# A change to a kernel

A Trainium2 kernel in Tile for eight cores. Each change is traced through the code before it is run; then its result is given, and at the end why.

## The inputs

From the reference program:

~~~python
kernel_name = 'mk_decoder_preln_d1_seqx_r4_0e44dd'
~~~

The reference program's inputs, by name, type and shape, before any split over the cores:

~~~text
x: bfloat16 [4, 512, 256]
ctx_768: bfloat16 [4, 512, 192]
L0_attn_Wq: bfloat16 [256, 256]
L0_attn_Wk: bfloat16 [256, 256]
L0_attn_Wv: bfloat16 [256, 256]
L0_attn_Wo: bfloat16 [256, 256]
L0_attn_bo: bfloat16 [256]
L0_xattn_Wq: bfloat16 [256, 256]
L0_xattn_bq: bfloat16 [256]
L0_xattn_Wkv: bfloat16 [192, 512]
L0_xattn_bkv: bfloat16 [512]
L0_xattn_Wo: bfloat16 [256, 256]
L0_xattn_bo: bfloat16 [256]
L0_ffn_gate_weight: bfloat16 [8, 256]
L0_ffn_ln_gamma: bfloat16 [256]
L0_ffn_ln_beta: bfloat16 [256]
L0_ffn_wi: bfloat16 [8, 256, 1024]
L0_ffn_wo: bfloat16 [8, 1024, 256]
L0_ffn_conf_w1: bfloat16 [128, 256]
L0_ffn_conf_b1: bfloat16 [128]
L0_ffn_conf_w2: bfloat16 [1, 128]
L0_ffn_conf_b2: bfloat16 [1]
L0_ffn_comp_w: bfloat16 [1, 256]
L0_ffn_comp_b: bfloat16 [1]
~~~

## The kernel

This version passes the check below. Parts that the changes do not touch are left out, as marked.

~~~python
import numpy as np
import ml_dtypes
import concourse.bass as bass
import concourse.tile as tile
from concourse import mybir
BF = mybir.dt.bfloat16
F32 = mybir.dt.float32
F16 = mybir.dt.float16
I32 = mybir.dt.int32
U32 = mybir.dt.uint32
ALU = mybir.AluOpType
ACTF = mybir.ActivationFunctionType
AX = mybir.AxisListType
NH = 16
EPS = 1e-5
NB = 11
# ... lines 17 to 22 left out
def host_tables():
# ... lines 24 to 32 left out
    tk = np.zeros((128, 2, 2, 256))
# ... lines 34 to 36 left out
    th, mb = [], []
    for h in range(2):
        tq = np.zeros((128, 2, 2, 128))
        mbh = np.zeros((128, 2, 512))
        for u in range(2):
            pq = 2 * (128 * u + i) + h
            ang = f[:, None] * pq[None, :]
            tq[:, u, 0], tq[:, u, 1] = np.cos(ang), np.sin(ang) * sgn[:, None]
# ... lines 45 to 51 stand in the diff
    mh = (d[:, None] // 16 == np.arange(8)[None, :]).astype(np.float32)
    e8 = np.tile(np.arange(8)[None, :], (128, 1))
    tc0 = np.concatenate(
        [np.eye(128), tri, np.ones((128, 128)), mh, 8.0 - e8, np.tile(np.arange(160)[None, :], (128, 1))], axis=1
    ).astype(bf)
    tk = tk.reshape(128, 2, 512).transpose(1, 0, 2).astype(bf)
    coef = np.zeros((8, 128, 16), np.float32)
# ... lines 59 to 63 left out
def kernel(tc, ins, outs):
# ... lines 65 to 76 left out
    ):
        cache = {}
        def t(name, shape, dt=BF):
            if name not in cache:
                cache[name] = sb.tile(shape, dt, name=name)
            return cache[name]
        def psc(shape=(128, 1024), dt=F32):
            return ps.tile(list(shape), dt, name="sc", tag="sc")
        def pm(shape, dt=F32):
            return ps.tile(shape, dt, name="m", tag="m")
        def po(shape, dt=F32):
            return ps.tile(shape, dt, name="o", tag="o")
        xs = t("xs", [128, 2, 2, 256])
        xv = ins["x"][0].rearrange("(u j two) d -> j u (two d)", u=2, two=2)
        nc.sync.dma_start(out=xs[:, 0].rearrange("p a d -> p (a d)"), in_=xv[:, 0])
        wqkv = t("wqkv", [128, 3, 2, 256])
# ... lines 93 to 117 stand in the diff
        nc.vector.memset(cx[:, :, 192:256], 0.0)
        nc.vector.memset(wkv[64:128, 1, :], 0.0)
        nc.sync.dma_start(out=cx[:, :, 0:192], in_=ins["ctx_768"][0].rearrange("(k p) d -> p k d", p=128))
# ... lines 121 to 123 left out
        for i, n in enumerate(["L0_attn_Wo", "L0_xattn_Wq", "L0_xattn_Wo"]):
            nc.sync.dma_start(out=w3[:, i], in_=ins[n][:, :].rearrange("(k p) d -> p k d", p=128))
        bob = t("bob", [128, 2, 256])
        xo = t("xo", [128, 2, 256])
# ... lines 128 to 150 left out
        epsb = t("epsb", [128, 2], F32)
# ... lines 152 to 158 left out
        Ph = [t(f"Ph{u}", [128, 2, 8, 128]) for u in range(2)]
        V = t("V", [128, 4, NH, 17])
        V2 = t("V2", [128, 4, NH, 17])
# ... lines 162 to 164 left out
        wsw = t("wsw", [128, 2, 2, 256])
        mhf = t("mhf", [128, 8], F32)
        def swap_weights(i, cp_):
            s4 = wqkv[:, i].rearrange("p k (a two) -> p k a two", two=2)
            d4 = wsw[:, i].rearrange("p k (a two) -> p k a two", two=2)
            cp_(d4[:, :, :, 0], s4[:, :, :, 1])
            cp_(d4[:, :, :, 1], s4[:, :, :, 0])
        def ln_stats(srcs, nm):
            n = len(srcs)
            st = t("st" + nm, [128, n, 6], F32)
            mv = t("mv" + nm, [128, n, 2], F32)
            for i, s in enumerate(srcs):
                nc.vector.bn_stats(out=st[:, i], in_=s)
                nc.vector.bn_aggr(out=mv[:, i], in_=st[:, i])
            rs = t("rs" + nm, [128, n], F32)
            nc.scalar.activation(rs[:], mv[:, :, 1], ACTF.Ln, bias=epsb[:, 0:1])
            nc.scalar.activation(rs[:], rs[:], ACTF.Exp, scale=-0.5)
            return mv, rs
        def mask8(eng, dst, src, hs=range(8)):
            h0, h1 = hs[0], hs[-1] + 1
# ... lines 185 to 193 left out
            for h in hs:
                if eng == "s":
                    nc.scalar.activation(dst[:, h], src, ACTF.Copy, scale=mhf[:, h : h + 1])
                else:
                    nc.gpsimd.tensor_scalar(
                        out=dst[:, h], in0=src, scalar1=mhf[:, h : h + 1], scalar2=1.0, op0=ALU.mult, op1=ALU.mult
                    )
        xnT = t("xnT", [128, 2, 4, 2, 64])
        QTm = t("QTm", [128, 2, 2, 8, 128])
# ... lines 203 to 339 stand in the diff
            for hd in range(NH):
                ct, h = hd // 8, hd % 8
                sp = pm([128, 512])
                if a == 0:
                    nc.tensor.matmul(sp[:], lhsT=QTm[:, u, ct, h, :], rhs=KT[:, ct, :], start=True, stop=True)
                else:
                    nc.tensor.matmul(sp[:], lhsT=Q2m[:, u, ct, h, :], rhs=K2T[:, ct, :], start=True, stop=True)
# ... lines 347 to 354 left out
                pp = xnT[:, 0].rearrange("p a b j -> p (a b j)")
                nc.scalar.activation(pp, ss[:], ACTF.Exp, scale=0.25, bias=mx[:])
                tp = pm([128, 4, 128], BF)
                for kt in range(4):
                    nc.tensor.transpose(tp[:, kt], pp[:, kt * 128 : (kt + 1) * 128], ident)
                pT = xnT[:, 1].rearrange("p a b j -> p a (b j)")
                nc.vector.tensor_copy(pT, tp[:])
# ... lines 362 to 380 stand in the diff
            nc.vector.tensor_tensor(out=res_out, in0=yp[:], in1=res_in, op=ALU.add)
        x2 = t("x2", [128, 2, 256], F32)
        x2b = t("x2b", [128, 2, 256], F32)
        x3 = t("x3", [128, 2, 256], F32)
# ... lines 385 to 402 stand in the diff
                    nc.tensor.matmul(
                        qp[:, ct], lhsT=w3[:, 1, k, ct * 128 : (ct + 1) * 128], rhs=xT[:, k], start=(k == 0), stop=(k == 1)
                    )
            q2 = wk.tile([128, 2, 128], BF, name="q2")
            for ct in range(2):
# ... lines 408 to 414 left out
        def ln34(u):
            st = t(f"st3{u}", [128, 6], F32)
            mv = t(f"mv3{u}", [128, 2], F32)
            nc.vector.bn_stats(out=st[:], in_=x3[:, u])
            nc.vector.bn_aggr(out=mv[:], in_=st[:])
            rs = t(f"rs3{u}", [128, 4], F32)
            nc.scalar.activation(rs[:, 0:1], mv[:, 1:2], ACTF.Ln, scale=1.0 + EPS, bias=epsb[:, 1:2])
# ... lines 422 to 432 stand in the diff
            )
            nc.gpsimd.tensor_tensor(out=resid[:, u], in0=x3[:, u], in1=xr[:], op=ALU.add)
        gwg = t("gwg", [128, 2, 8])
        gwb = t("gwb", [128, 2, 8])
# ... lines 437 to 452 stand in the diff
            nc.vector.tensor_reduce(out=m[:, 0:1], in_=lp[:], axis=AX.X, op=ALU.max)
            v = t(f"gv{u}", [128, 8], F32)
            nc.vector.scalar_tensor_tensor(out=v[:], in0=lp[:], scalar=m[:, 0:1], in1=w8, op0=ALU.is_equal, op1=ALU.mult)
            mv = t(f"gmv{u}", [128, 1], F32)
            nc.vector.tensor_reduce(out=mv[:], in_=v[:], axis=AX.X, op=ALU.max)
# ... lines 458 to 465 stand in the diff
            nc.vector.reciprocal(th[:, 1], th[:, 1])
            sm = t(f"sm{u}", [128, 1], F32)
            nc.vector.scalar_tensor_tensor(
                out=th[:, 0], in0=th[:, 0], scalar=1.0, in1=th[:, 1], op0=ALU.add, op1=ALU.mult, accum_out=sm[:]
            )
            nc.vector.reciprocal(wgt[:, u : u + 1], sm[:])
        def route(u):
            oh = ohc[:, 8 * u : 8 * u + 8]
            rk = pm([128, 2, 8])
            nc.tensor.matmul(rk[:, 0], lhsT=tri, rhs=oh, start=True, stop=True)
            nc.tensor.matmul(rk[:, 1], lhsT=ones, rhs=oh, start=True, stop=True)
            P = t(f"Pm{u}", [128, 384])
# ... lines 478 to 491 left out
        def gather(u, P, s0, s1, XT):
            gp = pm([128, 2, s1 - s0])
            for k in range(2):
                nc.tensor.matmul(gp[:, k], lhsT=z[:, u, k * 128 : (k + 1) * 128], rhs=P[:, s0:s1], start=True, stop=True)
            n = s1 - s0
            for a0 in range(0, n, 128):
                a1 = min(n, a0 + 128)
                for k in range(2):
                    nc.vector.tensor_scalar(
                        out=XT[:, k, s0 + a0 : s0 + a1],
                        in0=gp[:, k, a0:a1],
                        scalar1=colT[:, k : k + 1],
                        scalar2=colT[:, 2 + k : 3 + k],
                        op0=ALU.mult,
                        op1=ALU.add,
# ... lines 507 to 521 stand in the diff
                nc.vector.tensor_scalar(
# ... lines 523 to 535 stand in the diff
            nc.vector.tensor_scalar(out=P[:, 256:384], in0=iotaX, scalar1=r[:, 3:4], scalar2=None, op0=ALU.is_equal)
        def flat(ap, pat):
            return ap.rearrange(pat)
        alias = {
            (0, 0): flat(Q2m[:, 0], "p a h q -> p (a h q)"),
            (0, 1): flat(Q2m[:, 1], "p a h q -> p (a h q)"),
# ... lines 542 to 552 left out
        def spare_weights(u):
            xidi = t(f"xidi{u}", [128, 3], I32)
            for k in range(3):
                s = spare(u, 0, k)
                if u == 0:
                    ev = nc.values_load(xidi[0:1, k : k + 1], engines=(mybir.EngineType.SP,), min_val=0, max_val=7)
                    nc.sync.dma_start(out=wix[:, k], in_=wi[:, bass.ds(ev, 1)].rearrange("p o k i -> p (o k) i"))
                else:
                    ev = nc.values_load(xidi[0:1, k : k + 1], engines=(mybir.EngineType.DVE,), min_val=0, max_val=7)
                    for h in range(2):
                        nc.vector.tensor_copy(s[h], wi[:, bass.ds(ev, 1), h].rearrange("p o i -> p (o i)"))
            for k in range(3):
                s = spare(u, 1, k)
                ev = nc.values_load(xidi[0:1, k : k + 1], engines=(mybir.EngineType.Pool,), min_val=0, max_val=7)
                for h in range(2):
                    nc.gpsimd.tensor_copy(s[h], wo[:, bass.ds(ev, 1), 4 * h : 4 * h + 4].rearrange("p o i d -> p (o i d)"))
        def w_up(u, b, k, i):
            if b < 8:
                return wi[:, b, k, i * 128 : (i + 1) * 128]
            return spare(u, 0, b - 8)[k][:, i * 128 : (i + 1) * 128]
        def w_down(u, b, i):
# ... lines 574 to 633 stand in the diff
            nc.vector.tensor_scalar(out=lt[:], in0=rflat, scalar1=1e25, scalar2=None, op0=ALU.is_lt)
            sf = t("sf", [128, 64], F32)
            cnt = t("cnt", [128, 1], F32)
            nc.vector.scalar_tensor_tensor(
                out=sf[:], in0=rflat, scalar=1e-30, in1=lt[:], op0=ALU.is_gt, op1=ALU.mult, accum_out=cnt[:]
            )
            nc.vector.tensor_copy(ohc[:, 16:17], cnt[:])
# ... lines 641 to 645 left out
        def exchange_onehots():
            with tc.collective(replica_groups=ALLC, shared_outs=[ohall[:]], sems=1) as cc:
                (recv,) = cc.sems
                cc.remote_dma_broadcast_einops(ohall[:], ohc[:], remote_sem=recv, repeat="R p f -> S p R f")
                cc.wait_inc(recv, 16, acquire=[ohall[:]])
        def capacity():
# ... lines 652 to 660 left out
            for u in range(2):
# ... lines 662 to 665 left out
                for i, (l, r) in enumerate(seq):
                    nc.tensor.matmul(rg[:, u], lhsT=l, rhs=r, start=(i == 0), stop=(i == len(seq) - 1))
            for u in range(2):
                kk = wk.tile([128, 8], F32, name="kk")
                nc.vector.tensor_scalar(out=kk[:], in0=rg[:, u], scalar1=511.5, scalar2=None, op0=ALU.is_lt)
# ... lines 671 to 677 stand in the diff
                nc.tensor.matmul(cp[:], lhsT=PT[:, g], rhs=Y[:, g], start=(g == 0), stop=(g == 2))
            nc.vector.scalar_tensor_tensor(
                out=fin[:, u], in0=cp[:], scalar=keep[:, u : u + 1], in1=resid[:, u], op0=ALU.mult, op1=ALU.add
            )
        def output(u):
            with tc.collective(replica_groups=ALLC, shared_outs=[every[u]], sems=1) as cc:
                (recv,) = cc.sems
                cc.remote_dma_broadcast_einops(every[u], fin[:, u], remote_sem=recv, repeat="R p f -> S p R f")
                cc.wait_inc(recv, 16, acquire=[every[u]])
            ev_ = every[u].rearrange("p (b two) d -> p b two d", two=2)
            if u == 0:
                nc.sync.dma_start(out=ov[u], in_=ev_)
# ... lines 690 to 740 stand in the diff
                nc.gpsimd.tensor_copy(bvb[:, k], colT[:, 24 + k : 25 + k].to_broadcast([128, 128]))
            bp = pm([128, 256])
            for k in range(2):
                nc.tensor.matmul(bp[:], lhsT=bvb[:, k], rhs=w3[:, 2, k], start=(k == 0), stop=(k == 1))
            nc.vector.tensor_tensor(out=bo2[:], in0=bp[:], in1=bob[:, 1], op=ALU.add)
        def gate_setup():
            for k in range(2):
                nc.gpsimd.tensor_scalar(
                    out=gwg[:, k], in0=colT[:, 8 + 8 * k : 16 + 8 * k], scalar1=colT[:, k : k + 1], scalar2=1.0, op0=ALU.mult, op1=ALU.mult
# ... lines 750 to 776 stand in the diff
        tot = t("tot", [1, 1], F32)
        nc.vector.tensor_reduce(out=tot[:], in_=pc[0:1, :], axis=AX.X, op=ALU.add)
        flag = t("flag", [1, 1], I32)
        nc.vector.tensor_copy(flag[:], tot[:])
        rv = nc.values_load(flag[0:1, 0:1], min_val=0, max_val=65536)
        with tc.If(rv < 65536):
# ... lines 783 to 794 stand in the diff
~~~

## The check

Each version is built for the chip and then run in the instruction-level simulator with its race detector on. The run must end, and the outputs must be finite and agree with the reference within bounds. A version can fail by a data race, a semaphore race, a deadlock, NaN or inf, wrong values, a read of memory that it has not written, or a refusal by the build. The simulator fills memory that was never written with NaN and refuses most reads of bytes that still belong to an earlier tile. Tile gives a tile its slot at its first write; tiles of one tag take their slots in the order in which the code first writes them, while other ready work may be reordered; a deadlock over slots is found when the kernel is built. The race detector takes semaphore waits and drains, with what follows from them, as order. Queue order serves between TensorE's matmuls and transposes, except in the row-tile case below; on another engine it does not order a compute instruction's write after an earlier compute instruction's read, whatever the distance. It also counts as data races, when nothing orders them, two engines on one PSUM bank and 32-partition quadrant, reads included; two matmuls from different row tiles of one tiling mode into one bank and quadrant; and two Pool instructions in which different Q7 cores both read or both write the same 16 partitions, the cores being counted from each operand's start partition. A wait on an engine's compute instruction covers its earlier compute instructions. Most reads of SBUF or PSUM bytes last written under another tensor's name are refused, padding included.

## Change 1, to the kernel above

~~~diff
--- before.py
+++ after.py
@@ -45,7 +45,9 @@
             mbh[:, u] = np.where(posk[None, :] <= pq[:, None], 0.0, -1e30)
         md = (posk[0:128, None] <= (2 * j64 + h)[None, :]).astype(np.float32)
         trip = (2 * i[:, None] + 1 - h < 2 * i[None, :] + h).astype(np.float32)
-        th.append(np.concatenate([tq.reshape(128, 512), md, trip], axis=1))
+        sel = np.zeros((128, 2, 128))
+        sel[:, h] = np.eye(128)
+        th.append(np.concatenate([sel.reshape(128, 256), tq.reshape(128, 512), md, trip], axis=1))
         mb.append(mbh)
     th = np.stack(th).astype(bf)
     tri = (i[:, None] < i[None, :]).astype(np.float32)
@@ -93,25 +95,23 @@
         wq_v = [ins[n][:, :].rearrange("(k p) d -> p k d", p=128) for n in ["L0_attn_Wq", "L0_attn_Wk", "L0_attn_Wv"]]
         c0 = t("c0", [128, 560])
         nc.scalar.dma_start(out=c0[:], in_=tc0_d[:, :])
-        nc.sync.dma_start(out=wqkv[:, 0], in_=wq_v[0])
-        nc.scalar.dma_start(out=wqkv[:, 1], in_=wq_v[1])
+        nc.scalar.dma_start(out=wqkv[:, 0], in_=wq_v[0])
         nc.scalar.preload_act_table_set("natural_log_exp_and_others")
-        with tc.high_priority():
-            pidp = nc.tensor.partition_id()
-            hp_ = nc.tensor.snap(pidp % 2)
         pid = nc.sync.partition_id()
         hh = nc.sync.snap(pid % 2)
         ident, tri, ones = c0[:, 0:128], c0[:, 128:256], c0[:, 256:384]
         mh, w8 = c0[:, 384:392], c0[:, 392:400]
         iota32, iotaX = c0[:, 400:432], c0[:, 432:560]
-        ch = t("ch", [128, 704])
+        ch = t("ch", [128, 960])
         nc.sync.dma_start(out=ch[:], in_=th_d[bass.ds(hh, 1)].rearrange("o p w -> (o p) w"))
-        tabq = ch[:, 0:512].rearrange("p (u s q) -> p u s q", u=2, s=2)
-        mdiag, trip = ch[:, 512:576], ch[:, 576:704]
+        sel = ch[:, 0:256].rearrange("p (i j) -> p i j", i=2)
+        tabq = ch[:, 256:768].rearrange("p (u s q) -> p u s q", u=2, s=2)
+        mdiag, trip = ch[:, 768:832], ch[:, 832:960]
         tabk = t("tabk", [128, 2, 2, 256])
+        nc.sync.dma_start(out=wqkv[:, 1], in_=wq_v[1])
+        nc.sync.dma_start(out=xs[:, 1].rearrange("p a d -> p (a d)"), in_=xv[:, 1])
         nc.sync.dma_start(out=tabk[:, 0].rearrange("p s q -> p (s q)"), in_=tk_d[0])
         nc.sync.dma_start(out=wqkv[:, 2], in_=wq_v[2])
-        nc.sync.dma_start(out=xs[:, 1].rearrange("p a d -> p (a d)"), in_=xv[:, 1])
         nc.sync.dma_start(out=tabk[:, 1].rearrange("p s q -> p (s q)"), in_=tk_d[1])
         cx = t("cx", [128, 4, 256])
         wkv = t("wkv", [128, 2, 512])
@@ -203,137 +203,167 @@
         Q2m = t("Q2m", [128, 2, 2, 8, 128])
         KT = t("KT", [128, 2, 512])
         K2T = t("K2T", [128, 2, 512])
-        def stage1q(u):
-            if u == 0:
-                nc.gpsimd.tensor_copy(mhf[:], mh)
-                swap_weights(0, nc.gpsimd.tensor_copy)
-                swap_weights(1, nc.gpsimd.tensor_copy)
-            xn = wk.tile([128, 2, 256], BF, name="xn")
+        xq = t("xq", [128, 2, 2, 128])
+        xn = t("xn", [128, 2, 2, 256])
+        qr = t("qr", [128, 2, 2, 128])
+        def s1_stats(u):
+            st = t(f"st1{u}", [128, 2, 6], F32)
+            mv = t(f"mv1{u}", [128, 2, 2], F32)
             for i in range(2):
-                mv1, rs1 = ln_stats([xs[:, u, i]], f"1{u}{i}")
+                nc.vector.bn_stats(out=st[:, i], in_=xs[:, u, i])
+            for i in range(2):
+                nc.vector.bn_aggr(out=mv[:, i], in_=st[:, i])
+            rs = t(f"rs1{u}", [128, 2], F32)
+            nc.scalar.activation(rs[:], mv[:, :, 1], ACTF.Ln, bias=epsb[:, 0:1])
+            nc.scalar.activation(rs[:], rs[:], ACTF.Exp, scale=-0.5)
+            return mv, rs
+        def s1_norm(u, mv, rs):
+            for i in range(2):
                 nc.vector.tensor_scalar(
-                    out=xn[:, i], in0=xs[:, u, i], scalar1=mv1[:, 0, 0:1], scalar2=rs1[:, 0:1], op0=ALU.subtract, op1=ALU.mult
+                    out=xn[:, u, i], in0=xs[:, u, i], scalar1=mv[:, i, 0:1], scalar2=rs[:, i : i + 1], op0=ALU.subtract, op1=ALU.mult
                 )
+        def s1_transpose(u):
+            sp = po([128, 2, 128])
+            for k in range(2):
+                for i in range(2):
+                    nc.tensor.matmul(sp[:, k], lhsT=xn[:, u, i, k * 128 : (k + 1) * 128], rhs=sel[:, i], start=(i == 0), stop=(i == 1))
+            nc.scalar.copy(xq[:, u], sp[:])
+            for i in range(2):
                 pt = pm([128, 2, 128], BF)
                 for k in range(2):
-                    nc.tensor.transpose(pt[:, k], xn[:, i, k * 128 : (k + 1) * 128], ident)
-                ev = nc.vector.tensor_copy if (u, i) == (0, 1) else nc.scalar.copy
-                ev(xnT[:, :, 2 * u : 2 * u + 2, i, :], pt[:].rearrange("p k (a j) -> p k a j", a=2))
-            qp = pm([128, 2, 2, 128])
+                    nc.tensor.transpose(pt[:, k], xn[:, u, i, k * 128 : (k + 1) * 128], ident)
+                nc.scalar.copy(xnT[:, :, 2 * u : 2 * u + 2, i, :], pt[:].rearrange("p k (a j) -> p k a j", a=2))
+        def s1_qproj(u):
+            qp = po([128, 2, 2, 128])
             for ct in range(2):
                 for s in range(2):
                     w = wqkv[:, 0] if s == 0 else wsw[:, 0]
                     for k in range(2):
                         nc.tensor.matmul(
-                            qp[:, ct, s],
-                            lhsT=w[:, k, ct * 128 : (ct + 1) * 128],
-                            rhs=xnT[:, k, 2 * u : 2 * u + 2, bass.ds(hp_, 1), :],
-                            start=(k == 0),
-                            stop=(k == 1),
+                            qp[:, ct, s], lhsT=w[:, k, ct * 128 : (ct + 1) * 128], rhs=xq[:, u, k], start=(k == 0), stop=(k == 1)
                         )
+            return qp
+        def s1_qrope(u, qp):
             tq = wk.tile([128, 2, 2, 128], BF, name="tq")
             nc.vector.tensor_tensor(
                 out=tq[:], in0=qp[:], in1=tabq[:, u, None].to_broadcast([128, 2, 2, 128]), op=ALU.mult
             )
-            qr = wk.tile([128, 2, 128], BF, name="qr")
-            nc.vector.tensor_tensor(out=qr[:], in0=tq[:, :, 0], in1=tq[:, :, 1], op=ALU.add)
-            if u == 0:
-                mask8("s", QTm[:, u, 0], qr[:, 0], range(5, 8))
-                mask8("v", QTm[:, u, 0], qr[:, 0], range(0, 5))
-                mask8("g", QTm[:, u, 1], qr[:, 1], range(4, 8))
-                mask8("v", QTm[:, u, 1], qr[:, 1], range(0, 4))
-            else:
-                mask8("v", QTm[:, u, 0], qr[:, 0])
-                mask8("g", QTm[:, u, 1], qr[:, 1])
-        def stage1kv(u):
-            for ct in range(2):
-                kp = pm([128, 2, 256])
-                for s in range(2):
-                    w = wqkv[:, 1] if s == 0 else wsw[:, 1]
-                    for k in range(2):
-                        nc.tensor.matmul(
-                            kp[:, s],
-                            lhsT=w[:, k, ct * 128 : (ct + 1) * 128],
-                            rhs=xnT[:, k, 2 * u : 2 * u + 2],
-                            start=(k == 0),
-                            stop=(k == 1),
-                        )
-                tk = wk.tile([128, 2, 256], BF, name="tk")
-                nc.vector.tensor_tensor(out=tk[:], in0=kp[:], in1=tabk[:, u], op=ALU.mult)
-                nc.vector.tensor_tensor(out=KT[:, ct, 256 * u : 256 * u + 256], in0=tk[:, 0], in1=tk[:, 1], op=ALU.add)
+            nc.vector.tensor_tensor(out=qr[:, u], in0=tq[:, :, 0], in1=tq[:, :, 1], op=ALU.add)
+        def s1_kproj(u, ct, kp):
+            for s in range(2):
+                w = wqkv[:, 1] if s == 0 else wsw[:, 1]
+                for k in range(2):
+                    nc.tensor.matmul(
+                        kp[:, s],
+                        lhsT=w[:, k, ct * 128 : (ct + 1) * 128],
+                        rhs=xnT[:, k, 2 * u : 2 * u + 2],
+                        start=(k == 0),
+                        stop=(k == 1),
+                    )
+        def s1_krope(u, ct, kp):
+            tk = wk.tile([128, 2, 256], BF, name="tk")
+            nc.vector.tensor_tensor(out=tk[:], in0=kp, in1=tabk[:, u], op=ALU.mult)
+            nc.vector.tensor_tensor(out=KT[:, ct, 256 * u : 256 * u + 256], in0=tk[:, 0], in1=tk[:, 1], op=ALU.add)
+        def s1_v(u):
             vp = pm([128, 2, 256])
             for j in range(2):
-                kt = 2 * u + j
                 for k in range(2):
-                    nc.tensor.matmul(
-                        vp[:, j], lhsT=xnT[:, k, kt], rhs=wqkv[:, 2, k], start=(k == 0), stop=(k == 1)
-                    )
+                    nc.tensor.matmul(vp[:, j], lhsT=xnT[:, k, 2 * u + j], rhs=wqkv[:, 2, k], start=(k == 0), stop=(k == 1))
             nc.scalar.copy(V[:, 2 * u : 2 * u + 2, :, 0:16], vp[:].rearrange("p j (h d) -> p j h d", d=16))
+        def g_kv1():
+            ks = [pm([128, 2, 256])]
+            s1_kproj(1, 0, ks[0])
+            yield
+            s1_krope(1, 0, ks[0][:])
+            ks.append(pm([128, 2, 256]))
+            s1_kproj(1, 1, ks[1])
+            yield
+            s1_krope(1, 1, ks[1][:])
+            s1_v(1)
         Pb = t("Pb", [128, 4, 8, 128])
         pcount = [0]
         rcs = t("rcs", [128, 2, 2, NH], F32)
-        def attn_fast(a, u):
-            O = po([128, NH, 17])
-            Vt = V if a == 0 else V2
+        def make_chunks(a, u):
             if a == 0:
                 kts = [[0]] if u == 0 else [[0, 1], [2]]
-                chunks = [[(ct, kt, 0)] for g in kts for ct in range(2) for kt in g]
-                chunks.append([(0, 2 * u + 1, 64), (1, 2 * u + 1, 64)])
+                cs = [[(ct, kt, 0)] for g in kts for ct in range(2) for kt in g]
+                cs.append([(0, 2 * u + 1, 64), (1, 2 * u + 1, 64)])
             else:
-                chunks = [[(ct, kt, 0)] for ct in range(2) for kt in range(4)]
-            state = {"first": True, "n": 0}
-            total = sum(len(c) for c in chunks) * 8
-            def scores(ch_):
-                sc = psc()
-                n = 0
-                for ct, kt, q0 in ch_:
-                    w = 128 - q0
-                    ks = slice(kt * 128, (kt + 1) * 128)
-                    K, Q = (KT, QTm) if a == 0 else (K2T, Q2m)
-                    hw = 512 // w
-                    for h0 in range(0, 8, hw):
-                        hn = min(8, hw)
-                        nc.tensor.matmul(
-                            sc[:, n : n + hn * w], lhsT=K[:, ct, ks], rhs=Q[:, u, ct, h0 : h0 + hn, q0:128], start=True, stop=True
-                        )
-                        n += hn * w
-                return sc
-            def expo(ch_, sc):
-                if ch_[0][2] == 0:
-                    P = Pb[:, pcount[0] % 4]
-                    pcount[0] += 1
-                    nc.scalar.activation(P.rearrange("p h q -> p (h q)"), sc[:], ACTF.Exp, scale=0.25)
-                    if a == 0 and ch_[0][1] == 2 * u:
-                        v = P[:, :, 0:64]
-                        nc.vector.tensor_tensor(
-                            out=v, in0=v, in1=mdiag[:, None, :].to_broadcast([128, 8, 64]), op=ALU.mult
-                        )
-                    return [P]
-                P = Ph[u]
-                v = P[:].rearrange("p c h q -> p (c h) q")[:, :, 64:128]
-                nc.scalar.activation(v, sc[:].rearrange("p (c q) -> p c q", q=64), ACTF.Exp, scale=0.25)
-                nc.vector.tensor_tensor(out=v, in0=v, in1=mdiag[:, None, :].to_broadcast([128, 16, 64]), op=ALU.mult)
-                return [P[:, 0], P[:, 1]]
-            def pv(ch_, Ps):
-                for (ct, kt, q0), P in zip(ch_, Ps):
-                    for h in range(8):
-                        state["n"] += 1
-                        nc.tensor.matmul(
-                            O[:, ct * 8 + h, :],
-                            lhsT=P[:, h, :],
-                            rhs=Vt[:, kt, ct * 8 + h, :],
-                            start=state["first"],
-                            stop=state["n"] == total,
-                            skip_group_check=True,
-                        )
-                        state["first"] = False
+                cs = [[(ct, kt, 0)] for ct in range(2) for kt in range(4)]
+            ph = {"a": a, "u": u, "total": sum(len(c) for c in cs) * 8, "n": 0, "O": None}
+            return [(ph, c, i == len(cs) - 1) for i, c in enumerate(cs)]
+        def scores(chunk):
+            ph, c, _ = chunk
+            a, u = ph["a"], ph["u"]
+            sc = psc()
+            n = 0
+            for ct, kt, q0 in c:
+                w = 128 - q0
+                K, Q = (KT, QTm) if a == 0 else (K2T, Q2m)
+                hw = 512 // w
+                for h0 in range(0, 8, hw):
+                    hn = min(8, hw)
+                    nc.tensor.matmul(
+                        sc[:, n : n + hn * w],
+                        lhsT=K[:, ct, kt * 128 : (kt + 1) * 128],
+                        rhs=Q[:, u, ct, h0 : h0 + hn, q0:128],
+                        start=True,
+                        stop=True,
+                    )
+                    n += hn * w
+            return sc
+        def expo(chunk, sc):
+            ph, c, _ = chunk
+            u = ph["u"]
+            if c[0][2] == 0:
+                P = Pb[:, pcount[0] % 4]
+                pcount[0] += 1
+                nc.scalar.activation(P.rearrange("p h q -> p (h q)"), sc[:], ACTF.Exp, scale=0.25)
+                return [P], (P[:, :, 0:64] if ph["a"] == 0 and c[0][1] == 2 * u else None)
+            P = Ph[u]
+            v = P[:].rearrange("p c h q -> p (c h) q")[:, :, 64:128]
+            nc.scalar.activation(v, sc[:].rearrange("p (c q) -> p c q", q=64), ACTF.Exp, scale=0.25)
+            return [P[:, 0], P[:, 1]], v
+        def cut(v):
+            if v is not None:
+                n = v.shape[1]
+                nc.vector.tensor_tensor(out=v, in0=v, in1=mdiag[:, None, :].to_broadcast([128, n, 64]), op=ALU.mult)
+        def pv(chunk, Ps):
+            ph, c, _ = chunk
+            if ph["O"] is None:
+                ph["O"] = po([128, NH, 17])
+            Vt = V if ph["a"] == 0 else V2
+            for (ct, kt, q0), P in zip(c, Ps):
+                for h in range(8):
+                    ph["n"] += 1
+                    nc.tensor.matmul(
+                        ph["O"][:, ct * 8 + h, :],
+                        lhsT=P[:, h, :],
+                        rhs=Vt[:, kt, ct * 8 + h, :],
+                        start=ph["n"] == 1,
+                        stop=ph["n"] == ph["total"],
+                        skip_group_check=True,
+                    )
+        def attention(chunks, sides):
+            active, pending = [], []
             scs = [scores(chunks[0]), scores(chunks[1])]
             for i, c in enumerate(chunks):
-                Ps = expo(c, scs[i])
+                Ps, v = expo(c, scs[i])
+                active += [f() for f in sides.get(i, [])]
+                active = [g for g in active if next(g, StopIteration) is not StopIteration]
                 if i + 2 < len(chunks):
                     scs.append(scores(chunks[i + 2]))
-                pv(c, Ps)
-            return O
+                cut(v)
+                pending.append((c, Ps))
+                keep_last = v is not None and not c[2]
+                while len(pending) > (1 if keep_last else 0):
+                    pv(*pending.pop(0))
+            for g in active:
+                for _ in g:
+                    pass
+        def run(g):
+            for _ in g:
+                pass
         def attn_slow(a, u, mbt):
             O = po([128, NH, 17])
             Vt = V if a == 0 else V2
@@ -362,19 +392,22 @@
                 for kt in range(4):
                     nc.tensor.matmul(O[:, hd, :], lhsT=pT[:, kt], rhs=Vt[:, kt, hd, :], start=(kt == 0), stop=(kt == 3))
             return O
-        def normalise(a, u, O, wo_i, res_in, res_out):
+        def g_norm(a, u, getO, wo_i, res_in, res_out):
+            O = getO()
             rc = rcs[:, a, u]
             nc.vector.reciprocal(rc, O[:, :, 16])
             cxh = wk.tile([128, NH, 16], BF, name="cxh")
             nc.vector.tensor_tensor(
                 out=cxh[:], in0=O[:, :, 0:16], in1=rc[:, :, None].to_broadcast([128, NH, 16]), op=ALU.mult
             )
+            yield
             pt = pm([128, 2, 128], BF)
             cf2 = cxh[:].rearrange("p h d -> p (h d)")
             for k in range(2):
                 nc.tensor.transpose(pt[:, k], cf2[:, k * 128 : (k + 1) * 128], ident)
             cT = wk.tile([128, 2, 128], BF, name="cT")
             nc.vector.tensor_copy(cT[:], pt[:])
+            yield
             yp = pm([128, 256])
             for k in range(2):
                 nc.tensor.matmul(yp[:], lhsT=cT[:, k], rhs=w3[:, wo_i, k], start=(k == 0), stop=(k == 1))
@@ -385,18 +418,21 @@
         xb = t("xb", [128, 2, 256], F32)
         colT = t("colT", [128, 26], F32)
         bo2 = t("bo2", [128, 256], F32)
-        def q2_proj(u):
+        def g_q2(u):
             mv, rs = ln_stats([x2[:, u]], f"2{u}")
+            yield
             xn2 = wk.tile([128, 256], BF, name="xn2")
             nc.vector.tensor_scalar(
                 out=xn2[:], in0=x2[:, u], scalar1=mv[:, 0, 0:1], scalar2=rs[:, 0:1], op0=ALU.subtract, op1=ALU.mult
             )
             nc.gpsimd.tensor_tensor(out=x2b[:, u], in0=x2[:, u], in1=bo2[:], op=ALU.add)
+            yield
             pt = pm([128, 2, 128], BF)
             for k in range(2):
                 nc.tensor.transpose(pt[:, k], xn2[:, k * 128 : (k + 1) * 128], ident)
             xT = wk.tile([128, 2, 128], BF, name="xT")
             nc.vector.tensor_copy(xT[:], pt[:])
+            yield
             qp = pm([128, 2, 128])
             for ct in range(2):
                 for k in range(2):
@@ -422,11 +458,13 @@
             nc.scalar.activation(rs[:, 1:2], rs[:, 0:1], ACTF.Exp, scale=-0.5)
             nc.scalar.activation(rs[:, 2:3], mv[:, 1:2], ACTF.Ln, bias=epsb[:, 0:1])
             last = nc.scalar.activation(rs[:, 3:4], rs[:, 2:3], ACTF.Exp, scale=-0.5)
+            yield
             nc.vector.tensor_scalar(
                 out=z[:, u], in0=x3[:, u], scalar1=mv[:, 0:1], scalar2=rs[:, 1:2], op0=ALU.subtract, op1=ALU.mult
             )
             return mv, rs, last
-        def residual(u, mv, rs):
+        def residual(u):
+            mv, rs = fr[u][0:2]
             xr = wk.tile([128, 256], F32, name="xr", bufs=1)
             nc.vector.tensor_scalar(
                 out=xr[:], in0=x3[:, u], scalar1=mv[:, 0:1], scalar2=rs[:, 3:4], op0=ALU.subtract, op1=ALU.mult
@@ -437,16 +475,18 @@
         bbc = t("bbc", [128, 2, 128])
         ohc = t("ohc", [128, 17])
         wgt = t("wgt", [128, 2], F32)
-        def gating(u):
+        def g_gating(u):
             oh = ohc[:, 8 * u : 8 * u + 8]
-            lp = pm([128, 8])
-            for k in range(2):
-                nc.tensor.matmul(lp[:], lhsT=bbc[:, k], rhs=gwb[:, k], start=(k == 0), stop=False)
+            yield
             pt = pm([128, 2, 128], BF)
             for k in range(2):
                 nc.tensor.transpose(pt[:, k], z[:, u, k * 128 : (k + 1) * 128], ident)
             zT = wk.tile([128, 2, 128], BF, name="zT")
             nc.vector.tensor_copy(zT[:], pt[:])
+            yield
+            lp = pm([128, 8])
+            for k in range(2):
+                nc.tensor.matmul(lp[:], lhsT=bbc[:, k], rhs=gwb[:, k], start=(k == 0), stop=False)
             for k in range(2):
                 nc.tensor.matmul(lp[:], lhsT=zT[:, k], rhs=gwg[:, k], start=False, stop=(k == 1))
             m = t(f"gm{u}", [128, 2], F32)
@@ -458,8 +498,10 @@
             nc.vector.tensor_scalar(out=oh, in0=v[:], scalar1=mv[:, 0:1], scalar2=None, op0=ALU.is_equal)
             lg = t(f"lg{u}", [128, 8], F32)
             nc.vector.tensor_scalar(out=lg[:], in0=lp[:], scalar1=m[:, 0:1], scalar2=None, op0=ALU.subtract)
-            return lg
-        def weight(u, lg):
+            lgs[u] = lg
+        lgs = {}
+        def weight(u):
+            lg = lgs[u]
             th = t(f"th{u}", [128, 2, 8], F32)
             nc.scalar.activation(th[:, 0], lg[:], ACTF.Tanh, scale=0.5)
             nc.gpsimd.tensor_scalar(out=th[:, 1], in0=th[:, 0], scalar1=-1.0, scalar2=1.0, op0=ALU.mult, op1=ALU.add)
@@ -507,15 +549,18 @@
                     )
         zer = t("zer", [128, 8], F32)
         nc.gpsimd.memset(zer[:], 0.0)
-        def extras(u, rk, r, P):
+        def g_extras(u, rk, r, P):
             oh = ohc[:, 8 * u : 8 * u + 8]
             xe = t(f"xe{u}", [128, 4, 8], F32)
             nE = xe[:, 3]
             nc.vector.tensor_copy(nE, rk[:, 1])
+            nc.vector.tensor_scalar(out=r[:, 2:3], in0=r[:, 0:1], scalar1=31.5, scalar2=-1000.0, op0=ALU.is_lt, op1=ALU.mult)
             nc.vector.tensor_scalar(out=xe[:, 0], in0=nE, scalar1=32.5, scalar2=None, op0=ALU.is_gt)
+            yield
             nc.vector.scalar_tensor_tensor(out=xe[:, 0], in0=nE, scalar=64.5, in1=xe[:, 0], op0=ALU.is_gt, op1=ALU.add)
             nc.vector.scalar_tensor_tensor(out=xe[:, 0], in0=nE, scalar=96.5, in1=xe[:, 0], op0=ALU.is_gt, op1=ALU.add)
             nc.vector.tensor_tensor_scan(out=xe[:, 1], data0=xe[:, 0], data1=zer[:], initial=0.0, op0=ALU.add, op1=ALU.add)
+            yield
             xid = t(f"xid{u}", [128, 4], F32)
             tmp8 = t(f"tmp8{u}", [128, 3, 8], F32)
             for k in range(3):
@@ -523,13 +568,13 @@
                     out=tmp8[:, k], in0=xe[:, 1], scalar1=float(k) + 0.5, scalar2=None, op0=ALU.is_lt, op1=ALU.add, accum_out=xid[:, k : k + 1]
                 )
             xidi = t(f"xidi{u}", [128, 3], I32)
+            nc.vector.tensor_tensor(out=xe[:, 2], in0=xe[:, 1], in1=xe[:, 0], op=ALU.subtract)
             nc.vector.tensor_scalar(out=xidi[:], in0=xid[:, 0:3], scalar1=7.0, scalar2=None, op0=ALU.min)
-            nc.vector.tensor_tensor(out=xe[:, 2], in0=xe[:, 1], in1=xe[:, 0], op=ALU.subtract)
+            yield
             sc8 = t(f"sc8{u}", [128, 8], F32)
             nc.vector.scalar_tensor_tensor(
                 out=sc8[:], in0=xe[:, 2], scalar=32.0, in1=oh, op0=ALU.mult, op1=ALU.mult, accum_out=r[:, 1:2]
             )
-            nc.vector.tensor_scalar(out=r[:, 2:3], in0=r[:, 0:1], scalar1=31.5, scalar2=-1000.0, op0=ALU.is_lt, op1=ALU.mult)
             nc.vector.tensor_scalar(
                 out=r[:, 3:4], in0=r[:, 0:1], scalar1=r[:, 1:2], scalar2=r[:, 2:3], op0=ALU.add, op1=ALU.add
             )
@@ -574,60 +619,65 @@
             if b < 8:
                 return wo[:, b, i]
             return spare(u, 1, b - 8)[i // 4][:, (i % 4) * 256 : (i % 4 + 1) * 256]
-        def combine_matrix(u, P):
+        def combine_matrix(u):
+            P = fr[u][5]
             pt = pm([128, 3, 128], BF)
             for g in range(3):
                 nc.tensor.transpose(pt[:, g], P[:, g * 128 : (g + 1) * 128], ident)
             PT = t(f"PT{u}", [128, 3, 128])
             nc.vector.tensor_copy(PT[:], pt[:])
-            return PT
-        def experts_up(u, XT, hT, g):
-            blocks = list(range(4 * g, min(NB, 4 * g + 4)))
-            nb = len(blocks)
+        hTs = [t(f"hT{u}", [128, NB, 8, 32]) for u in range(2)]
+        XTs = [t(f"XT{u}", [128, 2, 352]) for u in range(2)]
+        def blocks_of(g):
+            return list(range(4 * g, min(NB, 4 * g + 4)))
+        def g_up(u, g, hold):
             hp = psc([128, 4, 8, 32])
-            for j, b in enumerate(blocks):
+            hold[(u, g)] = hp
+            for j, b in enumerate(blocks_of(g)):
                 for i in range(8):
                     for k in range(2):
                         nc.tensor.matmul(
                             hp[:, j, i],
                             lhsT=w_up(u, b, k, i),
-                            rhs=XT[:, k, b * 32 : (b + 1) * 32],
+                            rhs=XTs[u][:, k, b * 32 : (b + 1) * 32],
                             start=(k == 0),
                             stop=(k == 1),
                         )
+                    yield
+        def gelu(u, g, hold):
+            nb = len(blocks_of(g))
             nc.scalar.activation(
-                hT[:, 4 * g : 4 * g + nb].rearrange("p b i s -> p (b i s)"),
-                hp[:, 0:nb].rearrange("p b i s -> p (b i s)"),
+                hTs[u][:, 4 * g : 4 * g + nb].rearrange("p b i s -> p (b i s)"),
+                hold[(u, g)][:, 0:nb].rearrange("p b i s -> p (b i s)"),
                 ACTF.Gelu,
             )
-        def experts_down(u, hT, Y, g):
-            blocks = list(range(4 * g, min(NB, 4 * g + 4)))
-            nb = len(blocks)
+        def down(u, g):
+            nb = len(blocks_of(g))
             yp = pm([128, 256])
             for i in range(8):
-                for j, b in enumerate(blocks):
+                for j, b in enumerate(blocks_of(g)):
                     nc.tensor.matmul(
                         yp[32 * j : 32 * j + 32, :],
-                        lhsT=hT[:, b, i],
+                        lhsT=hTs[u][:, b, i],
                         rhs=w_down(u, b, i),
                         start=(i == 0),
                         stop=(i == 7),
                         tile_position=(0, 32 * j),
                     )
-            nc.vector.tensor_copy(Y[0 : 32 * nb, g], yp[0 : 32 * nb])
+            nc.vector.tensor_copy(Ys[u][0 : 32 * nb, g], yp[0 : 32 * nb])
         Ys = [t(f"Y{u}", [128, 3, 256]) for u in range(2)]
         for u in range(2):
             nc.gpsimd.memset(Ys[u][96:128, 2], 0.0)
-        def front(u):
-            mv, rs, last = ln34(u)
-            lg = gating(u)
+        fr = {}
+        def g_front(u):
+            mv, rs, last = yield from ln34(u)
+            fr[u] = [mv, rs, last]
+            yield from g_gating(u)
+            yield
             rk, r, P = route(u)
-            XT = t(f"XT{u}", [128, 2, 352])
-            gather(u, P, 0, 256, XT)
-            extras(u, rk, r, P)
-            gather(u, P, 256, 352, XT)
-            residual(u, mv, rs)
-            return last, lg, P, XT
+            fr[u] += [rk, r, P]
+            yield
+            gather(u, P, 0, 256, XTs[u])
         def ohcount():
             rflat = rcs[:].rearrange("p a u h -> p (a u h)")
             lt = t("lt", [128, 64], F32)
@@ -671,7 +721,8 @@
                 nc.vector.scalar_tensor_tensor(
                     out=kk[:], in0=kk[:], scalar=1.0, in1=ohc[:, 8 * u : 8 * u + 8], op0=ALU.mult, op1=ALU.mult, accum_out=keep[:, u : u + 1]
                 )
-        def finish(u, PT, Y):
+        def finish(u):
+            PT, Y = cache[f"PT{u}"], Ys[u]
             nc.vector.tensor_tensor(out=keep[:, u : u + 1], in0=keep[:, u : u + 1], in1=wgt[:, u : u + 1], op=ALU.mult)
             cp = po([128, 256])
             for g in range(3):
@@ -690,51 +741,88 @@
             else:
                 nc.sync.dma_start(out=ov[u, :, 0:2], in_=ev_[:, 0:2])
                 nc.scalar.dma_start(out=ov[u, :, 2:4], in_=ev_[:, 2:4])
-        def moe_rest(fr):
-            ohcount()
-            exchange_onehots()
-            last = fr[1][0]
+        def moe_tail(between):
+            hold = {}
+            def fillers():
+                yield from g_up(0, 0, hold)
+                yield from g_up(0, 1, hold)
+            fill = fillers()
+            def pe_fill(n):
+                for _ in range(n):
+                    next(fill, None)
+            ext = g_extras(0, *fr[0][3:6])
+            for n in between:
+                next(ext, None)
+                pe_fill(n)
+            run(ext)
+            run(fill)
+            last = fr[1][2]
             with tc.issue_after(last.ins):
-                pre = nc.scalar.preload_act_table_set("gelu_and_others")
+                nc.scalar.preload_act_table_set("gelu_and_others")
                 with tc.issue_after(last.ins):
-                    PTs, hTs = [], []
-                    for u in range(2):
-                        _, lg, P, XT = fr[u]
-                        hT = t(f"hT{u}", [128, NB, 8, 32])
-                        experts_up(u, XT, hT, 0)
-                        experts_up(u, XT, hT, 1)
-                        experts_down(u, hT, Ys[u], 0)
-                        experts_down(u, hT, Ys[u], 1)
-                        spare_weights(u)
-                        experts_up(u, XT, hT, 2)
-                        weight(u, lg)
-                        PTs.append(combine_matrix(u, P))
-                        if u == 0:
-                            capacity()
-                        experts_down(u, hT, Ys[u], 2)
-                        finish(u, PTs[u], Ys[u])
-                        output(u)
-        def cross_kv():
+                    ohcount()
+                    exchange_onehots()
+                    gelu(0, 0, hold)
+                    gelu(0, 1, hold)
+                    spare_weights(0)
+                    gather(0, fr[0][5], 256, 352, XTs[0])
+                    down(0, 0)
+                    ext = g_extras(1, *fr[1][3:6])
+                    run(g_up(1, 0, hold))
+                    gelu(1, 0, hold)
+                    down(0, 1)
+                    run(ext)
+                    weight(0)
+                    spare_weights(1)
+                    residual(0)
+                    run(g_up(0, 2, hold))
+                    gelu(0, 2, hold)
+                    combine_matrix(0)
+                    gather(1, fr[1][5], 256, 352, XTs[1])
+                    run(g_up(1, 1, hold))
+                    gelu(1, 1, hold)
+                    capacity()
+                    down(0, 2)
+                    finish(0)
+                    output(0)
+                    residual(1)
+                    weight(1)
+                    down(1, 0)
+                    run(g_up(1, 2, hold))
+                    gelu(1, 2, hold)
+                    combine_matrix(1)
+                    down(1, 1)
+                    down(1, 2)
+                    finish(1)
+                    output(1)
+        def g_ckv():
             ptc = pm([128, 26], BF)
             nc.tensor.transpose(ptc[:], rows[:], ident[0:26, 0:26])
             nc.vector.tensor_copy(colT[:], ptc[:])
-            cxT = t("cxT", [128, 2, 4, 128])
+            gate_setup()
+            yield
+            cxT = xs[:].rearrange("p a b (c d) -> p a (b c) d", d=128)
             for kt in range(4):
+                if kt == 2:
+                    yield
                 pt = pm([128, 2, 128], BF)
                 for k in range(2):
                     nc.tensor.transpose(pt[:, k], cx[:, kt, k * 128 : (k + 1) * 128], ident)
                 nc.scalar.copy(cxT[:, :, kt], pt[:])
             for ct in range(2):
+                yield
                 kp = pm([128, 512])
                 for k in range(2):
                     nc.tensor.matmul(kp[:], lhsT=wkv[:, k, ct * 128 : (ct + 1) * 128], rhs=cxT[:, k], start=(k == 0), stop=(k == 1))
                 nc.scalar.activation(K2T[:, ct], kp[:], ACTF.Identity, bias=colT[:, 6 + ct : 7 + ct])
             for kt2 in range(2):
+                yield
                 vp = pm([128, 2, 256])
                 for j in range(2):
                     for k in range(2):
                         nc.tensor.matmul(vp[:, j], lhsT=cxT[:, k, 2 * kt2 + j], rhs=wkv[:, k, 256:512], start=(k == 0), stop=(k == 1))
                 nc.scalar.copy(V2[:, 2 * kt2 : 2 * kt2 + 2, :, 0:16], vp[:].rearrange("p j (h d) -> p j h d", d=16))
+            yield
             nc.gpsimd.memset(V2[:, :, :, 16:17], 1.0)
             bvb = t("bvb", [128, 2, 128])
             for k in range(2):
@@ -750,27 +838,57 @@
                 )
                 nc.gpsimd.tensor_copy(gwb[:, k], colT[:, 8 + 8 * k : 16 + 8 * k])
                 nc.gpsimd.tensor_copy(bbc[:, k], colT[:, 2 + k : 3 + k].to_broadcast([128, 128]))
-        stage1q(0)
-        stage1kv(0)
-        stage1q(1)
-        O0 = attn_fast(0, 0)
-        stage1kv(1)
-        for u in range(2):
-            nc.gpsimd.tensor_tensor(out=xb[:, u], in0=xo[:, u], in1=bob[:, 0], op=ALU.add)
-        cross_kv()
-        normalise(0, 0, O0, 0, xb[:, 0], x2[:, 0])
-        q2_proj(0)
-        O1 = attn_fast(0, 1)
-        normalise(0, 1, O1, 0, xb[:, 1], x2[:, 1])
-        q2_proj(1)
-        C0 = attn_fast(1, 0)
-        gate_setup()
-        normalise(1, 0, C0, 2, x2b[:, 0], x3[:, 0])
-        fr = [front(0)]
-        C1 = attn_fast(1, 1)
-        normalise(1, 1, C1, 2, x2b[:, 1], x3[:, 1])
-        fr.append(front(1))
-        moe_rest(fr)
+        E = mybir.EngineType
+        with tc.manual_schedule(engines={E.PE, E.Activation, E.DVE}):
+            nc.gpsimd.tensor_copy(mhf[:], mh)
+            swap_weights(0, nc.gpsimd.tensor_copy)
+            swap_weights(1, nc.gpsimd.tensor_copy)
+            st = s1_stats(0)
+            s1_norm(0, *st)
+            s1_transpose(0)
+            st = s1_stats(1)
+            qp = s1_qproj(0)
+            s1_qrope(0, qp)
+            kp = psc([128, 2, 2, 256])
+            for ct in range(2):
+                s1_kproj(0, ct, kp[:, ct])
+            s1_norm(1, *st)
+            s1_krope(0, 0, kp[:, 0])
+            mask8("g", QTm[:, 0, 1], qr[:, 0, 1])
+            mask8("s", QTm[:, 0, 0], qr[:, 0, 0], range(4, 8))
+            mask8("v", QTm[:, 0, 0], qr[:, 0, 0], range(0, 4))
+            s1_v(0)
+            s1_krope(0, 1, kp[:, 1])
+            s1_transpose(1)
+            qp = s1_qproj(1)
+            s1_qrope(1, qp)
+            mask8("g", QTm[:, 1, 1], qr[:, 1, 1])
+            mask8("v", QTm[:, 1, 0], qr[:, 1, 0])
+            for u in range(2):
+                nc.gpsimd.tensor_tensor(out=xb[:, u], in0=xo[:, u], in1=bob[:, 0], op=ALU.add)
+            phases = [make_chunks(a, u) for a in range(2) for u in range(2)]
+            OP = [p[0][0] for p in phases]
+            def g_chain(u):
+                yield from g_norm(0, u, lambda: OP[u]["O"], 0, xb[:, u], x2[:, u])
+                yield from g_q2(u)
+            def g_chain3(u):
+                yield from g_norm(1, u, lambda: OP[2 + u]["O"], 2, x2b[:, u], x3[:, u])
+                yield from g_front(u)
+            attention(
+                sum(phases, []),
+                {
+                    0: [g_kv1],
+                    1: [g_ckv],
+                    3: [lambda: g_chain(0)],
+                    10: [lambda: g_chain(1)],
+                    18: [lambda: g_chain3(0)],
+                },
+            )
+            def between():
+                gaps = iter([12, 8, 20, 6, 6, 20, 8, 8])
+                for _ in g_chain3(1):
+                    yield next(gaps, 8)
+            moe_tail(between())
         tc.no_sync_barrier()
         pc = pm([128, 8])
         nc.tensor.matmul(pc[:], lhsT=ones, rhs=ohall[:, :, 16], start=True, stop=True)
@@ -783,12 +901,10 @@
             mbt = cx[:].rearrange("p a b -> p (a b)").rearrange("p (a b) -> p a b", a=2)
             nc.sync.dma_start(out=mbt, in_=mb_d[bass.ds(hh, 1)].rearrange("o p u w -> (o p) u w"))
             for u in range(2):
-                Os = attn_slow(0, u, mbt)
-                normalise(0, u, Os, 0, xb[:, u], x2[:, u])
-                q2_proj(u)
-            fr2 = []
+                run(g_norm(0, u, lambda: attn_slow(0, u, mbt), 0, xb[:, u], x2[:, u]))
+                run(g_q2(u))
             for u in range(2):
-                Os = attn_slow(1, u, None)
-                normalise(1, u, Os, 2, x2b[:, u], x3[:, u])
-                fr2.append(front(u))
-            moe_rest(fr2)
+                run(g_norm(1, u, lambda: attn_slow(1, u, None), 2, x2b[:, u], x3[:, u]))
+                if u == 0:
+                    run(g_front(0))
+            moe_tail(g for g in [0 for _ in g_front(1)])
~~~

### Trace

1. Hunks in order.
   - Host table: `th` gains `sel` (256 columns), so rows are 256+512+128 wide.
   - Loads: `wqkv[:, 0]` moves to the scalar queue and `wqkv[:, 1]` to sync. `ch` grows 704 to 960, and the partition-id snap on TensorE is gone.
   - Stage 1: split into `s1_*`. New tiles are `xq`, `xn`, `qr`, `st1u`, `mv1u` and `rs1u`, with PSUM tags `o`, `m` and `sc`.
   - Attention: one `attention(chunks, sides)` over 26 chunks, with side generators.
   - `normalise`, `q2_proj`, `ln34`, `gating`, `extras`, `front` and `cross_kv` become generators with `yield`.
   - `cxT` is now a view of `xs`.
   - Experts: `g_up`, `gelu`, `down` and `moe_tail`. `XTs`, `hTs`, `fr`, `lgs` and `hold` carry state.
   - Driver: `tc.manual_schedule` on PE, Activation and DVE, with sides at 0, 1, 3, 10 and 18. The slow path is rewritten.

2. Does `ch` still line up? The pieces are 256 + 512 + 64 + 128 = 960, and the views are 0:256, 256:768, 768:832 and 832:960. They match the concatenation `[sel, tq, md, trip]`. `sel[:, h] = np.eye(128)` makes the two-term matmul in `s1_transpose` pick `xn[:, u, h]` transposed, which is what the removed `bass.ds(hp_, 1)` picked. This closes.

3. Does stage 1 read anything early? `s1_norm(0)` follows `s1_stats(0)`; `s1_transpose(0)` writes `xq[:, 0]` and `xnT[:, :, 0:2]`; `s1_qproj(0)` reads `xq[:, 0]`. `kp = psc([128, 2, 2, 256])` is 4 KiB per partition, with one `ct` per 2 KiB half, so each 256-wide matmul stays within a bank. `qr[:, u]` is written before the masks. For u = 0 the masks cover heads 4–7 on scalar and 0–3 on vector for `ct` 0, and all eight on Pool for `ct` 1; for u = 1 they cover all eight on vector for `ct` 0 and all eight on Pool for `ct` 1. Nothing is missing.

4. Chunk numbering, by hand from `make_chunks`. Phase (0,0): `kts = [[0]]` gives 2 chunks plus a diagonal one, indices 0–2. Phase (0,1): 2·2 + 2·1 + 1 = 7, indices 3–9. Phases (1,0) and (1,1): 8 each, indices 10–17 and 18–25.

5. Could a phase's `O` be read before its last `pv`? `keep_last` is false when `c[2]` is true, so at i = 2, 9 and 17 the pending list empties. `g_chain(0)` starts at 3, `g_chain(1)` at 10 and `g_chain3(0)` at 18, each after the flush. `OP[u]["O"]` is then a tile rather than None. Closed by `while len(pending) > (1 if keep_last else 0)`.

6. When do K and V for the second half arrive? `g_kv1` steps at i = 0 (kproj ct 0), i = 1 (krope, kproj ct 1) and i = 2 (krope, `s1_v(1)`, end). The first chunk with kt = 2 is number 7, whose scores are traced at i = 5. That is in time.

7. `g_ckv`, one step per trip from i = 1, because `active += ...` is followed at once by `next`:
   - i = 1: `colT`, `gate_setup()`, yield.
   - i = 2: kt 0, 1, yield at kt 2.
   - i = 3: kt 2, 3, then the yield at ct 0.
   - i = 4: K2T ct 0, yield.
   - i = 5: K2T ct 1, then the yield at kt2 0.
   - i = 6: V2 0:2, yield.
   - i = 7: V2 2:4, then the last `yield`.
   - i = 8: V2 ones column, `bvb`, `bp`, and `nc.vector.tensor_tensor(out=bo2[:], in0=bp[:], in1=bob[:, 1], op=ALU.add)`.

8. `g_chain(0)`, from i = 3:
   - i = 3: reciprocal, `cxh`, yield.
   - i = 4: transposes, `cT`, yield.
   - i = 5: `yp`, `x2[:, 0]`; then `g_q2` runs `ln_stats` and yields.
   - i = 6: `xn2`, and `nc.gpsimd.tensor_tensor(out=x2b[:, u], in0=x2[:, u], in1=bo2[:], op=ALU.add)`, yield.
   - i = 7: `xT`.
   - i = 8: `qp`, then on to `q2` and `Q2m[:, 0]`.

   Chunk 10's scores are also traced at i = 8, after the sides. So `Q2m` and `K2T` are just in time, and V2 is ready for `pv` at i = 10.

9. Who writes `bo2` before the read at i = 6? The tile comes from `bo2 = t("bo2", [128, 256], F32)`, and its only printed write is the one in `g_ckv`, at i = 8. In the old driver `cross_kv()` ran whole before `q2_proj(0)`, so the write came first. Now the Pool read is traced two trips earlier. Can the scheduler put the write first? Dependencies follow trace order: a read traced before a write makes the write wait for the read. Pool's absence from the manual engine set therefore does not help. At i = 6 `bo2` has never been written and has not even received its slot. The finding is a read of unwritten bytes, on every schedule.

10. Is the value used? `x2b[:, 0]` is `res_in` in `g_chain3(0)` and goes into `x3[:, 0]`, hence into the output rows of u = 0. For u = 1, `g_chain(1)` reaches its `x2b` line at i = 13, after i = 8, so that half is sound. The fast path is always traced, so the slow path cannot rescue u = 0.

11. Remaining places. Two `sc` tiles are held by `g_up(0, 0)` and `g_up(0, 1)`. `gelu(0, 0)` is traced before `g_up(1, 0)`, `gelu(0, 1)` before `g_up(0, 2)`, `gelu(1, 0)` before `g_up(1, 1)` and `gelu(0, 2)` before `g_up(1, 2)`, so two slots would suffice. `rk` of route(1), tag `m`, is held until `run(ext)` while `gather`, `down(0, 0)` and `down(0, 1)` take other `m` tiles. The number of `m` slots is in left-out lines, so this stays open as a possible slot problem. With a free second slot it clears.

12. `cxT` over `xs`: the view is [128, 2, 4, 128] under the name `xs`. Its first write at i = 2 follows all the `s1_norm` reads, so it is an ordinary write after read that Tile tracks. `fr[0][3:6]` holds rk, r, P after `g_front(0)`, which ends at i = 25. `moe_tail` unpacks it after that.

13. Weighing. The certain fault is the Pool add that reads `bo2` at trip 6 while its first write is traced at trip 8. The slot question in step 11 is only possible. Forecast: the version is expected to fail by a read of never-written memory.

Verdict before the run: it reads memory that it has not written, or goes out of bounds (chance of passing: 6 in 100).

### Result

The version read memory that it had not written, or went out of bounds.

~~~text
concourse.bass_interp.WorkerFailure: Worker process crashed during simulation: 1 (exit code 1), 2 (exit code 1), 3 (exit code 1), 4 (exit code 1), 5 (exit code 1), 6 (exit code 1), 7 (exit code 1), 8 (exit code 1)
Worker 1 raised RuntimeError: Attempt to read data for sbuf tensor bo2_211 (id: 45) accessed memory that's uninitialized
(The other workers' errors are in this exception's `raised`, and on stderr.)
~~~

## Trying a fix

Step 9 found it: `bo2_211` is `bo2`, read by the Pool add of `g_q2(0)` at i = 6 and first written by `g_ckv` at i = 8. The add must be traced after that write; only `g_chain3` uses its result, from i = 18.

~~~diff
--- before.py
+++ after.py
@@ -426,5 +426,4 @@
                 out=xn2[:], in0=x2[:, u], scalar1=mv[:, 0, 0:1], scalar2=rs[:, 0:1], op0=ALU.subtract, op1=ALU.mult
             )
-            nc.gpsimd.tensor_tensor(out=x2b[:, u], in0=x2[:, u], in1=bo2[:], op=ALU.add)
             yield
             pt = pm([128, 2, 128], BF)
@@ -434,4 +433,5 @@
             nc.vector.tensor_copy(xT[:], pt[:])
             yield
+            nc.gpsimd.tensor_tensor(out=x2b[:, u], in0=x2[:, u], in1=bo2[:], op=ALU.add)
             qp = pm([128, 2, 128])
             for ct in range(2):
~~~

The add for u = 0 moves to i = 8, where `g_ckv` stands ahead of `g_chain(0)` in `active`, so the write of `bo2` is traced first. For u = 1 it moves to i = 15. No slot or PSUM use changes, and the build passed before. The risk left is a second fault behind the first, likely in the reordered tail, whose `alias` and `every` storage rests on left-out lines. Chance of passing: 77 in 100.

The patched version passed the check.

The run confirms that tracing the add at i = 8 for u = 0 clears the read and that no second fault stops the check; the patched version was not run on a chip. The patch cures the fault and gives up only the add's earlier place in the trace. "only `g_chain3` uses its result" is false: the slow path's `run(g_norm(1, u, ...))` reads `x2b` too, after `run(g_q2(u))` has rewritten it. The doubt about the tail's storage was a guess at left-out lines.

## Why change 1 failed

The rule comes from the code and from how Tile orders accesses: a write traced after a read waits for that read, so no schedule can put the write first. In the old driver `cross_kv()` ran whole before `q2_proj(0)`, which protected the add.

A chip would be harmed too (not run): the add would take leftover bytes in place of `bo2`, and `x2b[:, 0]` feeds the residual of the u = 0 output rows.

The trace in hindsight. Steps 7 to 9 decided it, and their counts hold on recount. Step 10's chunk 13 for u = 1 is also right. The patched version depends on one more count: at i = 8 `g_ckv` is advanced before `g_chain(0)`, because it entered `active` first.

Two slips had no effect. Step 1 says of `th` that "rows are 256+512+128 wide", which leaves out the 64 columns of `md`; step 2 has the right sum, 960. The other is in step 8: "So `Q2m` and `K2T` are just in time". That holds for `Q2m[:, 0]`, traced in chunk 8 just before the scores of chunk 10; `K2T` is complete at chunk 5, three chunks earlier.

Step 11 rested on left-out slot counts and stayed open. The simulator was reached, so the build found no slot deadlock here. The patched version has the same `rk` hold over the same `gather` and `down` tiles and passed, so that doubt is settled for the check.

To carry over. When straight-line calls become generators advanced once per loop trip, count for each tile shared between two generators the trip of every read and of the write whose value that read needs; within one trip, the order in which the generators are advanced decides. The old call order no longer puts the writer first.
